# A change to a kernel

A Trainium2 kernel in raw Bass. Each change is traced through the code before it is run; then its result is given, and at the end why.

## The inputs

From the reference program:

~~~python
kernel_name = 'mk_recurrent_d1_jaxref_r4_0fa64e'
~~~

The reference program's inputs, by name, type and shape:

~~~text
L0_attn_x: float32 [8, 512, 256]
L0_attn_Wq: float32 [256, 256]
L0_attn_Wk: float32 [256, 256]
L0_attn_Wv: float32 [256, 256]
L0_attn_Wo: float32 [256, 256]
L0_attn_Wf: float32 [16, 256]
L0_attn_delta: float32 [16]
L0_attn_norm_weight: float32 [256]
L0_ffn_gate_w: float32 [8, 256]
L0_ffn_w_gate: float32 [8, 1024, 256]
L0_ffn_w_up: float32 [8, 1024, 256]
L0_ffn_w_down: float32 [8, 256, 1024]
~~~

## The kernel

This version passes the check below. Parts that the changes do not touch are left out, as marked.

~~~python
from contextlib import ExitStack
import numpy as np
import concourse.bass as bass
from concourse import mybir
ALU = mybir.AluOpType
ACT = mybir.ActivationFunctionType
AX = mybir.AxisListType
F32 = mybir.dt.float32
F32R = mybir.dt.float32r
I32 = mybir.dt.int32
U32 = mybir.dt.uint32
P = 128
B, N, D = 8, 512, 256
H, HD = 16, 16
E, I = 8, 1024
CAP = N // E * 2
TPB = N // P
NT = B * TPB
KD = D // P
NL = E + H
NLP = 32
HH = H // KD
# ... lines 23 to 26 left out
MI = I // P
# ... lines 28 to 31 left out
TOPK_ROUND = 8
def f32(ap):
    return ap.bitcast(F32)
def spread(ap, n):
    return ap.unsqueeze(len(ap.shape)).broadcast_to([*ap.shape, n])
def build(nc, x, w_attn, w_logit, delta, norm_w, w_experts, out):
    xn_dram = nc.dram_tensor("xn_dram", [B * N, D], F32, kind="Internal").ap()
    xt_dram = nc.dram_tensor("xt_dram", [B, P, KD * N], F32, kind="Internal").ap()
    qk_dram = nc.dram_tensor("qk_dram", [2, 2, 2, D, N], F32, kind="Internal").ap()
    lb_tiles = nc.dram_tensor("lb_tiles", [NT, H, P], F32, kind="Internal").ap()
    s_dram = nc.dram_tensor("s_dram", [B, P, TPB * D], F32, kind="Internal").ap()
    ffn_dram = nc.dram_tensor("ffn_dram", [B * N, D], F32, kind="Internal").ap()
    x_tiles = x.rearrange("(t p) d -> p t d", p=P)
    xn_tiles = xn_dram.rearrange("(t p) d -> p t d", p=P)
    with ExitStack() as whole:
        def sb_in(stack):
            return lambda name, shape, dt=F32: stack.enter_context(nc.sbuf_tensor(name, shape, dt))
        def ps_in(stack):
            return lambda name, shape: stack.enter_context(nc.psum_tensor(name, shape, F32))
        def sems_in(stack):
            def make(*names):
                made = [stack.enter_context(nc.semaphore(n)) for n in names]
                return made if len(made) > 1 else made[0]
            return make
        def pair_in(stack):
            make = sems_in(stack)
            return lambda name: [make(f"{name}0"), make(f"{name}1")]
        makers = (sb_in, ps_in, sems_in, pair_in)
        sb = sb_in(whole)
        d_out = sems_in(whole)("d_out")
# ... lines 62 to 70 stand in the diff
        exp_tot = sb("exp_tot", [P, KD, NT])
        block_mask = sb("block_mask", [P, G4, 2, HD])
        one_col = sb("one_col", [P, 1])
        v_pad = sb("v_pad", [P, TPB, HH, 3, HD])
        arena = sb("arena", [P, NT * D], F32R)
        fixed = (q_stacks(arena), v_pad, block_mask, one_col)
        qs1, xg, small = sb("qs1", [P, KD, N]), sb("xg", [P, TPB, D]), sb("small", [P, TPB * D])
        logits = qs1[:, :, :].rearrange("p k n -> p (k n)")[:, 0:NT * NL].rearrange("p (t n) -> p t n", n=NL)
        turned = (xg[:, :, :].rearrange("p t d -> p (t d)"), small)
        tri, ones = sb("tri", [P, P]), sb("ones", [P, P])
        head_rows = sb("head_rows", [H, KD, P])
        delta_row = sb("delta_row", [P, H])
        xt_stored = pair_in(whole)("xt_stored")
        normalise(nc, stage_of(makers), x_tiles, xn_tiles, xt_dram, w_attn, w_logit, delta, norm_w, ident, tri, ones,
                  head_rows, delta_row, logits, turned, xt_stored, attn_w, wo_r, arena, fixed)
        mixed(nc, stage_of(makers), x, out, xn_dram, xt_dram, qk_dram, lb_tiles, s_dram, ffn_dram, w_experts, d_out,
              ident, tri, ones, head_rows, delta_row, logits, qs1, xg, small, xt_stored, aff_t, top_val, top_at,
              neg_lb, exp_rest, exp_tot, attn_w, wo_r, topk, arena, fixed)
# ... lines 89 to 96 left out
def normalise(nc, stage, x_tiles, xn_tiles, xt_dram, w_attn, w_logit, delta, norm_w, ident, tri, ones, head_rows,
              delta_row, logits, turned, xt_stored, attn_w, wo_r, arena, fixed):
    stack, sb, ps, sem, pair = stage
    SHARED = range(3, B)
    SLOTS = 4
    KEPT = 2
    with stack:
# ... lines 104 to 117 left out
        t_ps = [ps(f"t_ps{s}", [P, KD, N]) for s in range(2)]
        l_ps = [ps(f"l_ps{s}", [P, 512]) for s in range(2)]
        lt_ps = [ps(f"lt_ps{s}", [P, 512]) for s in range(2)]
        x_in = [sem(f"x_in{b}") for b in range(B)]
        w_in, consts, setup = sem("w_in"), sem("consts"), sem("setup")
        w_hi, w_lo, wo_scaled = sem("w_hi"), sem("w_lo"), sem("wo_scaled")
        st, aggr, var_done, root, nw = sem("st"), sem("aggr"), sem("var_done"), sem("root"), sem("nw")
        xn_done = [sem(f"xn_done{b}") for b in range(B)]
        xn_stored = [sem(f"xn_stored{s}") for s in range(SLOTS)]
        t_done, t_read, kept_hi, kept_lo = pair("t_done"), pair("t_read"), sem("kept_hi"), sem("kept_lo")
# ... lines 128 to 130 left out
        with nc.Block() as block:
# ... lines 132 to 148 left out
            def _(pool):
                pool.memset(ident[:, :], 0.0).then_inc(consts, 1)
# ... lines 151 to 154 left out
                pool.affine_select(out=ident[:, :], in_=ident[:, :], compare_op=ALU.not_equal, fill=1.0,
# ... lines 156 to 176 left out
                def finish_root(g):
                    r = slice(g * 2 * TPB, (g + 1) * 2 * TPB)
                    pool.wait_ge(root, g + 1)
                    for k in range(2):
# ... lines 181 to 183 left out
                        pool.tensor_tensor(newton[:, r], rstd[:, r], rstd[:, r], ALU.mult).then_inc(nw, 1)
                        pool.wait_ge(nw, at + 1)
                        pool.tensor_tensor(newton[:, r], newton[:, r], var[:, r], ALU.mult).then_inc(nw, 1)
                        pool.wait_ge(nw, at + 2)
                        pool.tensor_scalar(newton[:, r], newton[:, r], -0.5, 1.5, ALU.mult, ALU.add).then_inc(nw, 1)
                        pool.wait_ge(nw, at + 3)
                        pool.tensor_tensor(rstd[:, r], rstd[:, r], newton[:, r], ALU.mult).then_inc(nw, 1)
                    pool.wait_ge(nw, 10 * g + 8)
                    pool.tensor_tensor(shift[:, r], rstd[:, r], mv[:, r, 0], ALU.mult).then_inc(nw, 1)
                    pool.wait_ge(nw, 10 * g + 9)
                    pool.tensor_scalar(shift[:, r], shift[:, r], -1.0, None, ALU.mult).then_inc(nw, 1)
# ... lines 195 to 200 left out
                for b in range(KEPT):
                    pool.wait_ge(kept_hi, b + 1)
                    pool.tensor_tensor(xt_at[b][:, LO, :, :], turned[b][:, :].rearrange("p (k n) -> p k n", k=KD),
                                       f32(xt_at[b][:, HI, :, :]), ALU.subtract).then_inc(kept_lo, 1)
                pool.wait_ge(w_hi, 2)
                for n in (1, 0, 2):
                    pool.tensor_tensor(attn_w[:, LO, n, :, :], w_raw[:, n, :, :], f32(attn_w[:, HI, n, :, :]),
                                       ALU.subtract).then_inc(w_lo, 1)
                pool.tensor_tensor(wo_r[:, LO, :, :], w_raw[:, 3, :, :], f32(wo_r[:, HI, :, :]),
                                   ALU.subtract).then_inc(w_lo, 1)
            @block.scalar
            def _(act):
# ... lines 213 to 216 left out
                def roots(g):
                    r = slice(g * 2 * TPB, (g + 1) * 2 * TPB)
                    act.wait_ge(var_done, g + 1)
                    act.activation(rstd[:, r], var[:, r], ACT.Abs_reciprocal_sqrt).then_inc(root, 1)
                def scaled(b):
# ... lines 222 to 226 left out
                    for t in range(TPB // parts(b)):
                        tile = b * TPB + t
                        ins = act.activation(xn[s][:, t, :], x_all[:, tile, :], ACT.Identity,
                                             scale=rstd[:, tile:tile + 1], bias=shift[:, tile:tile + 1])
                    ins.then_inc(xn_done[b], 1)
# ... lines 232 to 267 left out
            def _(dve):
# ... lines 269 to 272 left out
                def variances(g):
# ... lines 274 to 278 left out
                    dve.tensor_scalar(var[:, first:last], mv[:, first:last, 1], LN_EPS, None, ALU.add)\
                       .then_inc(var_done, 1)
                def scaled(b):
# ... lines 282 to 286 left out
                    for t in range(TPB // 2, TPB):
                        tile = b * TPB + t
                        ins = dve.tensor_scalar(xn[s][:, t, :], x_all[:, tile, :], mv[:, tile, 0:1],
                                                rstd[:, tile:tile + 1], ALU.subtract, ALU.mult)
                    ins.then_inc(xn_done[b], 1)
# ... lines 292 to 303 left out
                for g in range(3):
# ... lines 305 to 307 left out
                    if g == 1:
                        dve.wait_ge(w_in, 64)
                        for k in range(KD):
                            dve.tensor_scalar(w_raw[:, 3, k, :], w_raw[:, 3, k, :], norm_col[:, k:k + 1], None,
                                              ALU.mult).then_inc(wo_scaled, 1)
# ... lines 313 to 330 left out
            def _(pe):
                pe.wait_ge(consts, 8)
                def turn(b):
# ... lines 334 to 339 left out
                    for k in range(KD):
                        for t in range(TPB):
                            mm = pe.transpose(t_ps[s][:, k, t * P:(t + 1) * P], xn[b % SLOTS][:, t, k * P:(k + 1) * P],
                                              ident[:, :])
                    mm.then_inc(t_done[s], 1)
                def project(b):
# ... lines 346 to 349 left out
                    for k in range(KD):
                        for t in range(TPB):
                            at = slice(k * N + t * P, k * N + (t + 1) * P)
                            mm = pe.matmul(l_ps[s][t * NLP:(t + 1) * NLP, 0:P], wl[:, k, :], turned[s][:, at],
                                           start=(k == 0), stop=(k == KD - 1), skip_group_check=True)
                    mm.then_inc(l_done[s], 1)
                def turn_back(b):
# ... lines 357 to 360 left out
                    pe.transpose(lt_ps[s][:, 0:P], l_sb[s][:, :], ident[:, :]).then_inc(lt_done[s], 1)
# ... lines 362 to 369 left out
def top_step(dve, topk, n, aff_t, top_val, top_at):
    r, step = n // 3, n % 3
    at = slice(r * TOPK_ROUND, (r + 1) * TOPK_ROUND)
    if n:
        dve.wait_ge(topk, n)
    if step == 0:
        dve.max(top_val[:, at], aff_t[:, :]).then_inc(topk, 1)
    elif step == 1:
        dve.max_index(top_at[:, at], top_val[:, at], aff_t[:, :]).then_inc(topk, 1)
    else:
        dve.match_replace(aff_t[:, :], top_val[:, at], aff_t[:, :], -1.0).then_inc(topk, 1)
def mixed(nc, stage, x, out, xn_dram, xt_dram, qk_dram, lb_tiles, s_dram, ffn_dram, w_experts, d_out, ident, tri, ones,
          head_rows, delta_row, logits, qs1, xg, small, xt_stored, aff_t, top_val, top_at, neg_lb, exp_rest, exp_tot,
          attn_w, wo_r, topk, arena, fixed):
    stack, sb, ps, sem, pair = stage
# ... lines 385 to 389 left out
    HALVES = B // TPB
    STEPS = HALVES * MI
    AHEAD = 8
    TS, XS = B * SB, E * STEPS
    LAST = AHEAD + XS + 1
    GATE, UP, DOWN = 0, KD * P, 2 * KD * P
    ROUNDS = CAP // TOPK_ROUND
# ... lines 397 to 399 left out
    FIRST = [("k", 0, 0), ("k", 0, 1), ("q", 0, 0), ("q", 0, 1), ("v", 0, 0)]
# ... lines 401 to 405 left out
    SPECIAL = {("gate", 3): ("top", 0, 0), ("gate", 5): ("x", 0, 0)}
# ... lines 407 to 415 left out
    order = {job: n for n, job in enumerate(FIRST)}
    for u in range(LAST):
        for where in ("gate", "down"):
            if job_of(where, u):
                order[job_of(where, u)] = len(order)
    IQ = {("k", 0): 0, ("k", 1): 1, ("q", 0): 2, ("q", 1): 3}
    def piece(first, words):
        return f32(arena[:, first:first + words])
    def by_tile(ap):
        return ap.rearrange("p (t h) -> p t h", h=H)
    with stack:
        xt = x_pieces(arena)
        s_at = [piece(1024 * b, 1024) for b in range(B)]
        k_st = [sb(f"k_st{s}", [3 * PAIR, NPAIR, P], F32R) for s in range(2)]
# ... lines 430 to 436 stand in the diff
        dec_both = sb("dec_both", [P, 2, G4, P])
        dec = [dec_both[:, s, :, :] for s in range(2)]
        state, sq = (small[:, n * D:(n + 1) * D].rearrange("p (k n) -> p k n", k=KD) for n in range(2))
        s_sb = [small[:, n * D:(n + 1) * D] for n in range(2, 4)]
        e_row = sb("e_row", [P, KD, N])
        ot = sb("ot", [P, 2, KD, P], F32R)
        peak = sb("peak", [P, NT])
        tot_t = sb("tot_t", [H, NT])
        ms = sb("ms", [P, NT])
        ln_ms = sb("ln_ms", [P, NT])
        r0 = sb("r0", [P, NT])
        r1 = sb("r1", [P, NT])
        r2 = sb("r2", [P, NT])
        w_raw = [sb(f"w_raw{s}", [P, BW]) for s in range(2)]
        w_r = sb("w_r", [P, MI, 2, BW], F32R)
        xgt = sb("xgt", [P, 2, KD, B * CAP], F32R)
        sg = sb("sg", [P, 512])
        hid_r = [sb(f"hid_r{s}", [P, 2, 512], F32R) for s in range(2)]
        y_sb = sb("y_sb", [P, TPB, D])
        gate_all = sb("gate_all", [P, E, B])
        idx_all = sb("idx_all", [P, E, B], I32)
        batch_base = sb("batch_base", [P, B, E])
        f_at = [f32(w_r[:, b, :, :]).rearrange("p l n -> p (l n)")[:, 0:TPB * D] for b in range(B)]
        x_at = [t[:, :, :].rearrange("p a b -> p (a b)") for t in (qs[0], qs[1], lb_row[0], lb_row[1], k_f, xg)] \
# ... lines 461 to 467 stand in the diff
        lf, tot = c1, en
        lb = by_tile(sg[:, :])
        lbt = lb_row[1][:, TPB:2 * TPB, :]
        g_row = [e_row[:, :, :].rearrange("p k n -> p (k n)"), small[:, :]]
        g_ps = ps("g_ps", [P, 512])
        up_ps = [ps(f"up_ps{s}", [P, 512]) for s in range(2)]
        y_ps = ps("y_ps", [P, TPB, D])
        a_ps = ps("a_ps", [P, G4, P])
        o_ps = ps("o_ps", [P, 512])
        m_ps = ps("m_ps", [P, 512])
        o_both = o_ps[:, 0:D].rearrange("p (k n) -> p k n", k=KD)
# ... lines 479 to 485 stand in the diff
        xt_in, row_in, lb_in, masked = pair("xt_in"), sem("row_in"), pair("lb_in"), sem("masked")
        st_in, qk_out, qk_th, qk_hi, lo_done = pair("st_in"), pair("qk_out"), sem("qk_th"), sem("qk_hi"), sem("lo_done")
        e_done, a_done, a_read, av_done = sem("e_done"), sem("a_done"), sem("a_read"), sem("av_done")
        row_exp, qs_done, inter_done = sem("row_exp"), sem("qs_done"), sem("inter_done")
        s_step, s_done, o_sq, o_hi, o_lo = sem("s_step"), sem("s_done"), sem("o_sq"), sem("o_hi"), sem("o_lo")
        s_out = pair("s_out")
        zero_set, zeroed, base_set = sem("zero_set"), sem("zeroed"), sem("base_set")
        w_in, w_hi, w_lo = pair("w_in"), sem("w_hi"), sem("w_lo")
        gathered, x_hi, scattered, y_read = sem("gathered"), sem("x_hi"), sem("scattered"), sem("y_read")
        g_done, sg_done, t_done = sem("g_done"), sem("sg_done"), sem("t_done")
        up_done, h_done, hh_done, hl_done, dn_done = (sem("up_done"), sem("h_done"), sem("hh_done"),
                                                      sem("hl_done"), sem("dn_done"))
        r_step, x_in, s_in = sem("r_step"), sem("x_in"), sem("s_in")
        f_in, g2_done, c_step, o_done, o_out = sem("f_in"), sem("g2_done"), sem("c_step"), sem("o_done"), sem("o_out")
        f_in = [sem(f"f_in{b}") for b in range(B)]
        def block_of(u):
            m = u % SB - 2
            n = u // SB * MI + m
            return n if 0 <= m < MI and n < E * MI else None
        with nc.Block() as block:
            @block.sync
            def _(sp):
                def load_x(b):
# ... lines 509 to 511 left out
                    sp.wait_ge(m_done, order["v", b - 2, 1] + 1)
# ... lines 513 to 539 left out
                def load_stacks(ch):
# ... lines 541 to 546 left out
                    cols = slice(c * P, (c + 1) * P)
# ... lines 548 to 555 left out
                def store_s(ch):
                    sp.wait_ge(m_read, order["y", ch // TPB, ch % TPB] + 1)
                    c = ch % TPB
                    sp.dma_start(s_dram[ch // TPB, :, c * D:(c + 1) * D], s_sb[ch % 2]).then_inc(s_out[ch % 2], 16)
                def fetch_x(b):
                    sp.dma_start(x_at[b].rearrange("p (t d) -> p t d", t=TPB),
                                 x[b * N:(b + 1) * N, :].rearrange("(t p) d -> p t d", p=P)).then_inc(x_in, 16)
# ... lines 563 to 566 left out
                def fetch_f(b):
                    sp.dma_start(f_at[b].rearrange("p (t d) -> p t d", t=TPB),
                                 ffn_dram[b * N:(b + 1) * N, :].rearrange("(t p) d -> p t d", p=P)).then_inc(f_in[b], 16)
                def store_out(b):
                    sp.wait_ge(o_done, b + 1)
                    sp.dma_start(out[b * N:(b + 1) * N, :].rearrange("(t p) d -> p t d", p=P),
# ... lines 573 to 591 left out
                for u in range(LAST):
                    b, at = u // SB, u % SB
                    if u >= 1 and block_of(u - 1) is not None and block_of(u - 1) + 2 < E * MI:
# ... lines 595 to 599 left out
                    if u == TS - SB + 2:
                        sp.wait_ge(m_done, order["v", B - 1, 1] + 1)
# ... lines 602 to 611 left out
                    if u == TS:
# ... lines 613 to 617 left out
                        sp.wait_ge(m_done, order["x", E - 1, 3] + 1)
# ... lines 619 to 623 left out
                    if u == TS + 3:
                        fetch_s(B - 1)
                        sp.wait_ge(scattered, 16 * TPB * (2 * E - 1))
# ... lines 627 to 634 left out
                sp.wait_ge(scattered, 16 * TPB * 2 * E)
# ... lines 636 to 641 left out
            def _(pool):
                def mask(n):
                    pool.wait_ge(lb_in[n % 2], 16 * (n // 2 + 1))
                    pool.affine_select(out=lb_row[n % 2][:, :, :], in_=lb_row[n % 2][:, :, :], compare_op=ALU.is_ge, fill=MASKED,
                                       base=0, pattern=[[0, HH], [1, P]], channel_multiplier=-1).then_inc(masked, 1)
                def low(n):
                    pool.wait_ge(w_hi, n + 1)
                    pool.tensor_tensor(w_r[:, n % MI, LO, :], w_raw[n % 2][:, :], f32(w_r[:, n % MI, HI, :]),
                                       ALU.subtract).then_inc(w_lo, 1)
                def x_low(b):
                    pool.wait_ge(xt_hi, b - 1)
# ... lines 653 to 659 stand in the diff
                    if half == 1:
                        pool.wait_ge(m_done, order["x", e, 1] + 1)
                    elif e >= 1:
                        pool.wait_ge(m_done, order["x", e - 1, 3] + 1)
                    for t in range(TPB):
                        b = half * TPB + t
                        pool.indirect_dma_start(
                            out=xg[:, t, :], out_offset=None, in_=xn_dram[:, :],
                            in_offset=bass.IndirectOffsetOnAxis(ap=idx_all[:, e, b:b + 1], axis=0))\
                            .then_inc(gathered, 16)
                def scatter(n):
                    e, half = n // HALVES, n % HALVES
# ... lines 672 to 674 left out
                    for t in range(TPB):
                        b = half * TPB + t
                        pool.indirect_dma_start(
                            out=ffn_dram[:, :],
                            out_offset=bass.IndirectOffsetOnAxis(ap=idx_all[:, e, b:b + 1], axis=0),
                            in_=y_sb[:, t, :], in_offset=None, compute_op=ALU.add).then_inc(scattered, 16)
                pool.tensor_tensor(z, logits[:, :, E:NL], delta_row[:, :].unsqueeze(1).broadcast_to([P, NT, H]),
                                   ALU.add).then_inc(chain, 1)
                pool.iota(batch_base[:, :, :], pattern=[[N, B], [0, E]], base=0, channel_multiplier=0,
                          allow_small_or_imprecise_dtypes=True).then_inc(base_set, 1)
                def low_part(i):
                    which, m = (k_f, i) if i < 2 else (qs[0], i - 2)
                    pool.wait_ge(qk_hi, i + 1)
                    pool.tensor_tensor(qk_r[i % 2][:, LO, :], which[:, m, :], f32(qk_r[i % 2][:, HI, :]),
                                       ALU.subtract).then_inc(lo_done, 1)
                pool.wait_ge(a_step, 2)
                pool.tensor_scalar(u_sum, en, 1.0, None, ALU.add).then_inc(chain, 1)
                pool.wait_ge(chain, 2)
                pool.tensor_scalar(c1, u_sum, -1.0, None, ALU.add).then_inc(chain, 1)
                pool.wait_ge(chain, 3)
                pool.tensor_tensor(c1, en, c1, ALU.subtract).then_inc(chain, 1)
# ... lines 696 to 698 left out
                pool.tensor_tensor(c1, c1, ru, ALU.mult).then_inc(chain, 1)
                pool.tensor_tensor(z, z, ln_u, ALU.subtract).then_inc(chain, 1)
                pool.wait_ge(chain, 7)
                pool.tensor_tensor(lf, z, c1, ALU.subtract).then_inc(chain, 1)
# ... lines 703 to 705 left out
                pool.tensor_tensor(exp_rest[:, :, :], tot, lb, ALU.subtract).then_inc(chain, 1)
# ... lines 707 to 710 left out
                for u in range(LAST):
# ... lines 712 to 718 left out
                    if u % SB == SB - 1 and u // SB + 1 < E:
                        gather(u // SB + 1, 0)
                    if u % SB == MI and u // SB < E:
# ... lines 722 to 724 left out
                    if block_of(u) is not None:
                        low(block_of(u))
                scatter(2 * E - 1)
                pool.wait_ge(scattered, 16 * TPB * 2 * E)
            @block.scalar
            def _(act):
                def evacuate(job):
                    kind, b, m = job
                    n = order[job]
                    if kind in ("k", "q"):
                        act.wait_ge(m_done, n + 1)
                        act.activation(th[:, :], m_ps[:, :], ACT.Tanh, scale=0.5).then_inc(qk_th, 1)
                    elif kind == "v":
                        act.wait_ge(m_done, n + 1)
                        act.activation(v_pad[:, 2 * m:2 * m + 2, :, 0:3:2, :].rearrange("p c r s d -> p (c r) s d"),
                                       m_ps[:, :].rearrange("p (r s d) -> p r s d", s=2, d=HD), ACT.Copy)\
                           .then_inc(m_read, 1)
                    elif kind == "x":
                        half, kk = m // 2, m % 2
                        act.wait_ge(m_done, n + 1)
                        if b >= 1:
                            act.wait_ge(up_done, (b - 1) * STEPS + (half + 1) * MI)
                        act.activation(xgt[:, HI, kk, half * 512:(half + 1) * 512], m_ps[:, :], ACT.Copy)\
                           .then_inc(x_hi, 1)
                    elif kind == "y":
                        ch = b * TPB + m
                        act.wait_ge(m_done, n + 1)
                        if ch >= 2:
                            act.wait_ge(s_out[ch % 2], 16 * (ch // 2))
                        act.activation(s_sb[ch % 2], m_ps[:, 0:D], ACT.Copy)
                        act.activation(ms[:, ch:ch + 1], m_ps[:, D:D + 1], ACT.Copy).then_inc(m_read, 1)
                def split(job):
                    kind, b, m = job
                    if kind in ("k", "q"):
                        n = 4 * b + IQ[kind, m]
                        whole = k_f if kind == "k" else qs[b % 2]
                        act.wait_ge(m_read, order[job] + 1)
# ... lines 762 to 764 left out
                def decays(t):
# ... lines 766 to 769 left out
                    for j in range(G4):
                        h = g * G4 + j
                        ins = act.activation(dec[p][:, j, :], lb_row[t // 2 % 2][:, h % HH, :], ACT.Exp,
                                             bias=neg_lb[:, ch, h:h + 1])
                    ins.then_inc(e_done, 1)
# ... lines 775 to 777 left out
                def o_halves(ch):
                    act.wait_ge(av_done, NG * (ch + 1))
                    if ch >= 1:
                        act.wait_ge(m_done, order["y", (ch - 1) // TPB, (ch - 1) % TPB] + 1)
# ... lines 782 to 792 left out
                act.wait_ge(soft, 2)
                act.activation(aff, aff, ACT.Exp).then_inc(aff_exp, 1)
# ... lines 795 to 872 left out
            def _(dve):
                def evacuate(job):
                    kind, b, m = job
                    n = order[job]
                    if kind in ("k", "q"):
                        whole = k_f if kind == "k" else qs[b % 2]
                        dve.wait_ge(qk_th, 4 * b + IQ[kind, m] + 1)
                        dve.scalar_tensor_tensor(out=whole[:, m, :], in0=th[:, :], scalar=1.0, in1=m_ps[:, :],
                                                 op0=ALU.add, op1=ALU.mult).then_inc(m_read, 1)
                    elif kind == "kt":
                        dve.wait_ge(m_done, n + 1)
                        if b == 0 and m == 0:
                            dve.wait_ge(a_step, 10)
                        dve.scalar_tensor_tensor(
                            out=kd[:, :].rearrange("p (h d) -> p h d", h=H),
                            in0=m_ps[:, 0:D].rearrange("p (h d) -> p h d", h=H), scalar=0.5,
                            in1=spread(exp_rest[:, b * TPB + m, :], HD), op0=ALU.mult, op1=ALU.mult)\
                           .then_inc(m_read, 1)
                    elif kind == "u":
                        advance(b, m, n)
                    elif kind == "x":
                        half, kk = m // 2, m % 2
                        dst = slice(half * 512, (half + 1) * 512)
                        dve.wait_ge(x_hi, 4 * b + m + 1)
                        dve.tensor_tensor(xgt[:, LO, kk, dst], m_ps[:, :], f32(xgt[:, HI, kk, dst]), ALU.subtract)\
                           .then_inc(m_read, 1)
# ... lines 899 to 909 stand in the diff
                    at = 3 * b + c
                    dve.wait_ge(m_done, n + 1)
                    dve.wait_ge(inter_done, at)
                    if b == 0 and c == 0:
                        for s in range(2):
                            dve.wait_ge(xt_stored[s], 16 * (B // 2 - 1))
                    if c == 0:
                        dve.tensor_tensor(state, new, pairs, ALU.mult).then_inc(m_read, 1)
                        dve.sem_inc(s_done, 1)
                        return
                    dve.wait_ge(s_done, at)
                    for kk in range(KD):
                        ins = dve.scalar_tensor_tensor(
                            out=state[:, kk, :], in0=state[:, kk, :], scalar=exp_tot[:, kk, b * TPB + c:b * TPB + c + 1],
                            in1=new[:, kk, :], op0=ALU.mult, op1=ALU.add)
                    ins.then_inc(m_read, 1)
                    dve.wait_ge(m_read, n + 1)
                    dve.tensor_tensor(state, state, pairs, ALU.mult).then_inc(s_done, 1)
                def split(job):
                    kind, b, m = job
                    if kind in ("k", "q"):
                        n = 4 * b + IQ[kind, m]
                        whole = k_f if kind == "k" else qs[b % 2]
                        if b >= 1:
                            dve.wait_ge(qk_hi, n + 1)
                            dve.tensor_tensor(qk_r[n % 2][:, LO, :], whole[:, m, :], f32(qk_r[n % 2][:, HI, :]),
                                              ALU.subtract).then_inc(lo_done, 1)
                        if IQ[kind, m] == 3:
                            dve.wait_ge(row_exp, b + 1)
                            dve.wait_ge(lo_done, n + 1)
                            dve.scalar_tensor_tensor(out=qs[b % 2][:, :, :], in0=qs[b % 2][:, :, :], scalar=0.5, in1=e_row[:, :, :],
                                                     op0=ALU.mult, op1=ALU.mult).then_inc(qs_done, 1)
                def score(t):
                    p = t % 2
                    dve.wait_ge(a_done, t + 1)
                    dve.wait_ge(e_done, t + 1)
                    dve.scalar_tensor_tensor(out=dec[p], in0=a_ps[:, :, :], scalar=0.25, in1=dec[p],
                                             op0=ALU.mult, op1=ALU.mult).then_inc(a_read, 1)
                def gated(n):
                    e, half = n // HALVES, n % HALVES
# ... lines 950 to 956 stand in the diff
                        ins = dve.tensor_scalar(y_sb[:, t, :], y_ps[:, t, :], gate_all[:, e, b:b + 1], None, ALU.mult)
                        if t % 2 == 1:
                            ins.then_inc(y_read, 1)
                def combine(f):
                    if f == 0:
                        dve.wait_ge(x_in, 16 * B)
                        dve.wait_ge(s_in, 16 * B)
                    dve.wait_ge(g2_done, f + 1)
                    g, scales = g_row[f % 2], r2 if f < F_EARLY else r1
                    if f < F_EARLY:
                        dve.scalar_tensor_tensor(out=g, in0=g, scalar=1.0, in1=f_at[f],
                                                 op0=ALU.add, op1=ALU.mult).then_inc(c_step, 1)
                        dve.wait_ge(c_step, 2 * f + 1)
                    for t in range(TPB):
                        at = slice(t * D, (t + 1) * D)
                        tile = f * TPB + t
                        ins = dve.scalar_tensor_tensor(out=g[:, at], in0=g[:, at], scalar=scales[:, tile:tile + 1],
                                                       in1=s_at[f][:, at], op0=ALU.mult, op1=ALU.mult)
                    ins.then_inc(c_step, 1)
                    dve.wait_ge(c_step, f + min(f, F_EARLY - 1) + 2)
                    dve.tensor_tensor(x_at[f], g, x_at[f], ALU.add).then_inc(o_done, 1)
                def newton(step):
                    if step == 0:
                        dve.tensor_scalar(ms[:, :], ms[:, :], 1.0 / D, RMS_EPS, ALU.mult, ALU.add).then_inc(r_step, 1)
                        return
                    dve.wait_ge(r_step, 3)
                    dve.tensor_tensor(r1[:, :], r0[:, :], r0[:, :], ALU.mult).then_inc(r_step, 1)
                    dve.wait_ge(r_step, 4)
                    dve.tensor_tensor(r1[:, :], r1[:, :], ms[:, :], ALU.mult).then_inc(r_step, 1)
                    dve.wait_ge(r_step, 5)
                    dve.tensor_scalar(r1[:, :], r1[:, :], -0.5, 1.5, ALU.mult, ALU.add).then_inc(r_step, 1)
                    dve.wait_ge(r_step, 6)
                    dve.tensor_tensor(r1[:, :], r1[:, :], r0[:, :], ALU.mult).then_inc(r_step, 1)
                    dve.wait_ge(r_step, 7)
                    dve.tensor_scalar(r2[:, :], r1[:, :], 0.5, None, ALU.mult).then_inc(r_step, 1)
                    dve.wait_ge(r_step, 8)
                def search(first, rounds):
                    for n in range(3 * first, 3 * (first + rounds)):
                        top_step(dve, topk, n, aff_t, top_val, top_at)
                router = logits[:, :, 0:E]
                dve.tensor_reduce(peak[:, :], router, AX.X, ALU.max).then_inc(soft, 1)
                dve.wait_ge(soft, 1)
                dve.tensor_tensor(aff, router, spread(peak[:, :], E), ALU.subtract).then_inc(soft, 1)
                dve.wait_ge(aff_exp, 1)
                dve.tensor_reduce(peak[:, :], aff, AX.X, ALU.add).then_inc(soft, 1)
# ... lines 1002 to 1012 stand in the diff
                    search(done, rounds)
                    done += rounds
                    evacuate(job)
                search(done, BESIDE_JOB[-1])
                done += BESIDE_JOB[-1]
                for u in range(LAST):
                    n = u - AHEAD
                    first, second = job_of("gate", u), job_of("down", u)
                    if 0 <= n < XS:
                        dve.wait_ge(sg_done, n + 1)
                        dve.scalar_tensor_tensor(out=sg[:, :], in0=sg[:, :], scalar=1.0, in1=g_ps[:, :],
                                                 op0=ALU.add, op1=ALU.mult).then_inc(t_done, 1)
                    if first:
                        evacuate(first)
                    if 0 <= n < XS:
                        dve.wait_ge(up_done, n + 1)
                        dve.wait_ge(t_done, n + 1)
                        dve.tensor_tensor(up_ps[n % 2][:, :], sg[:, :], up_ps[n % 2][:, :], ALU.mult).then_inc(h_done, 1)
                    if u < TS:
                        score(u)
                    if first:
                        split(first)
                    if 0 <= n < XS:
                        dve.wait_ge(hh_done, n + 1)
                        dve.tensor_tensor(hid_r[n % 2][:, LO, :], up_ps[n % 2][:, :], f32(hid_r[n % 2][:, HI, :]),
                                          ALU.subtract).then_inc(hl_done, 1)
                    if u % NG == 0 and NG <= u <= TS:
                        dve.wait_ge(o_hi, u // NG)
                        dve.tensor_tensor(ot[:, LO, :, :], o_both, f32(ot[:, HI, :, :]), ALU.subtract).then_inc(o_lo, 1)
                    if u in BESIDE_STEP:
                        search(done, BESIDE_STEP[u])
# ... lines 1044 to 1050 stand in the diff
                        gated(n // MI - 1)
                    if second:
                        evacuate(second)
                        split(second)
                    if u == TS + 1:
                        dve.wait_ge(m_read, order["y", B - 1, TPB - 1] + 1)
                        newton(0)
                    if u == TS + 2:
                        newton(1)
                    if 0 <= u - TS - 5 < F_EARLY:
                        combine(u - TS - 5)
# ... lines 1062 to 1064 left out
            def _(pe):
                def make(job):
                    kind, b, m = job
                    n = order[job]
                    if n:
                        pe.wait_ge(m_read, n)
                    if kind in ("k", "q"):
# ... lines 1072 to 1074 left out
                        for j, (wp, xp) in enumerate(PASSES):
                            for kk in range(KD):
                                mm = pe.matmul(m_ps[:, :], attn_w[:, wp, sec, kk, m * P:(m + 1) * P], xt[b % 2][:, xp, kk, :],
                                               start=(j == 0 and kk == 0),
                                               stop=(j == len(PASSES) - 1 and kk == KD - 1))
                    elif kind == "v":
                        for c in range(2):
                            at = slice((2 * m + c) * P, (2 * m + c + 1) * P)
                            for j, (xp, wp) in enumerate(PASSES):
                                for kk in range(KD):
                                    mm = pe.matmul(m_ps[:, c * D:(c + 1) * D], xt[b % 2][:, xp, kk, at], attn_w[:, wp, 2, kk, :],
                                                   start=(c == 0 and j == 0 and kk == 0),
                                                   stop=(j == len(PASSES) - 1 and kk == KD - 1), skip_group_check=True)
                    elif kind == "kt":
                        for kk in range(KD):
                            mm = pe.transpose(m_ps[:, kk * P:(kk + 1) * P], k_f[:, kk, m * P:(m + 1) * P], ident[:, :])
                    elif kind == "u":
                        for kk in range(KD):
                            mm = pe.matmul(m_ps[:, kk * P:(kk + 1) * P], kd[:, kk * P:(kk + 1) * P],
                                           v_pad[:, m, kk * G4:(kk + 1) * G4, 0:3:2, :], start=True, stop=True)
                    elif kind == "x":
                        half, kk = m // 2, m % 2
                        pe.wait_ge(gathered, 16 * TPB * (2 * b + half + 1))
                        for t in range(TPB):
                            mm = pe.transpose(m_ps[:, t * P:(t + 1) * P], xg[:, t, kk * P:(kk + 1) * P], ident[:, :])
                    elif kind == "y":
                        pe.wait_ge(o_lo, b * TPB + m + 1)
                        for j, (xp, wp) in enumerate(PASSES):
                            for kk in range(KD):
                                pe.matmul(m_ps[:, 0:D], ot[:, xp, kk, :], wo_r[:, wp, kk, :], start=(j == 0 and kk == 0),
                                          stop=(j == len(PASSES) - 1 and kk == KD - 1))
                        for kk in range(KD):
                            mm = pe.matmul(m_ps[:, D:D + 1], sq[:, kk, :], one_col[:, :], start=(kk == 0),
# ... lines 1108 to 1115 stand in the diff
                    if g == 0:
                        pe.wait_ge(st_in[ch % 2], 16 * LOADS * (ch // 2 + 1))
                    if t >= 1:
                        pe.wait_ge(a_read, t)
                    for j in range(G4 // 2):
                        r = g * G4 // 2 + j
                        mm = pe.matmul(a_ps[:, 2 * j:2 * j + 2, :], k_st[ch % 2][:, r, :], q_st[ch % 2][:, r, :, :],
                                       start=(j == 0), stop=True, skip_group_check=True)
                    mm.then_inc(a_done, 1)
                def values(t):
                    ch, g, p = t // NG, t % NG, t % 2
                    b, c, kk, late = ch // TPB, ch % TPB, g // 2, g % 2
                    if g == 0:
                        pe.wait_ge(m_read, order["v", b, c // 2] + 1)
                        if ch >= 1:
                            pe.wait_ge(o_lo, ch)
                        if c >= 1:
                            pe.wait_ge(s_done, 3 * b + c)
                            pe.wait_ge(qs_done, b + 1)
                            for k in range(KD):
                                mm = pe.matmul(o_ps[:, k * P:(k + 1) * P], state[:, k, :],
                                               qs[b % 2][:, k, c * P:(c + 1) * P], start=(k == 0), stop=False,
                                               skip_group_check=True)
                            mm.then_inc(inter_done, 1)
                    pe.wait_ge(a_read, t + 1)
                    for j in range(G4):
                        pads = v_pad[:, c, kk * G4 + j, :, :].rearrange("p a d -> p (a d)")
                        mm = pe.matmul(o_ps[2 * HD * j:2 * HD * (j + 1), kk * P:(kk + 1) * P],
                                       pads[:, late * HD:late * HD + 2 * HD], dec[p][:, j, :],
                                       start=(c == 0 and late == 0), stop=(late == 1), skip_group_check=True)
                    mm.then_inc(av_done, 1)
                def gate_up(n, sec, bank):
                    half, m = n // MI % HALVES, n % MI
                    for j, (a, b) in enumerate(PASSES):
                        for k in range(KD):
                            at = sec + k * P
                            mm = pe.matmul(bank[:, :], w_r[:, m, a, at:at + P], xgt[:, b, k, half * 512:(half + 1) * 512],
                                           start=(j == 0 and k == 0), stop=(j == len(PASSES) - 1 and k == KD - 1))
                    return mm
                def gate(n):
                    e, half, m = n // STEPS, n // MI % HALVES, n % MI
                    if half == 0:
                        pe.wait_ge(w_lo, e * MI + m + 1)
                    if m == 0:
                        pe.wait_ge(m_read, order["x", e, 2 * half + 1] + 1)
# ... lines 1161 to 1167 left out
                def down(n):
                    p, m = n % 2, n % MI
                    pe.wait_ge(hl_done, n + 1)
                    for j in range(TPB):
                        if m == 0 and j % 2 == 0 and n >= MI:
                            pe.wait_ge(y_read, 2 * (n // MI - 1) + j // 2 + 1)
                        for q, (a, b) in enumerate(PASSES):
                            mm = pe.matmul(y_ps[:, j, :], hid_r[p][:, a, j * P:(j + 1) * P], w_r[:, m, b, DOWN:DOWN + D],
                                           start=(m == 0 and q == 0 and j % 2 == 0),
                                           stop=(m == MI - 1 and q == len(PASSES) - 1), skip_group_check=True)
                    mm.then_inc(dn_done, 1)
# ... lines 1179 to 1187 stand in the diff
                pe.wait_ge(chain, 8)
                pe.matmul(lb_ps[:, :], tri[:, :], flat, start=True, stop=True).then_inc(lb_summed, 1)
                pe.matmul(tot_ps, ones[:, :], flat, start=True, stop=True).then_inc(tot_summed, 1)
                for t in range(NT):
                    mm = pe.matmul(head_ps[0:H, t:t + 1], lf[:, t, :], ones[:, 0:1], start=True, stop=True)
                mm.then_inc(tot_summed, 1)
                make(FIRST[3])
                pe.wait_ge(a_step, 6)
                for k in range(KD):
                    mm = pe.matmul(head_ps[:, (k + 1) * NT:(k + 2) * NT], head_rows[:, k, :], tot_t[:, :],
                                   start=True, stop=True)
                mm.then_inc(head_tot, 1)
                for g in range(TPB):
                    mm = pe.transpose(lbt_ps[:, g * P:(g + 1) * P], lb[:, g * 8:(g + 1) * 8, :]
                                      .rearrange("p t h -> p (t h)"), ident[:, :])
                mm.then_inc(lb_turned, 1)
# ... lines 1204 to 1224 left out
def kernel(L0_attn_x, L0_attn_Wq, L0_attn_Wk, L0_attn_Wv, L0_attn_Wo, L0_attn_Wf, L0_attn_delta,
# ... lines 1226 to 1241 left out
    w_experts = np.stack([
        np.concatenate([blocks(L0_ffn_w_gate[e]), blocks(L0_ffn_w_up[e]),
                        np.asarray(L0_ffn_w_down[e]).T.reshape(MI, P, D)], 2) for e in range(E)], 0)
    arrays = {
        "x": np.asarray(L0_attn_x).reshape(B * N, D),
# ... lines 1247 to 1256 left out
    out = nc.dram_tensor("out", (B * N, D), F32, kind="ExternalOutput").ap()
    build(nc, out=out, **aps)
    result = run_bass_kernel_spmd(nc, [arrays], core_ids=[0])
    return result.results[0]["out"].reshape(B, N, D)
~~~

## The check

Each version is built for the chip and then run in the instruction-level simulator with its race detector on. The run must end, and the outputs must be finite and agree with the reference within bounds. A version can fail by a data race, a semaphore race, a deadlock, NaN or inf, wrong values, a read of memory that it has not written, or a refusal by the build. The simulator fills memory that was never written with NaN and refuses most reads of bytes that still belong to an earlier tile.

## Change 1, to the kernel above

~~~diff
--- before.py
+++ after.py
@@ -62,9 +62,9 @@
         ident = sb("ident", [P, P])
         wo_r = sb("wo_r", [P, 2, KD, D], F32R)
         attn_w = sb("attn_w", [P, 2, 3, KD, D], F32R)
-        aff_t = sb("aff_t", [B * E, N])
-        top_val = sb("top_val", [B * E, CAP])
-        top_at = sb("top_at", [B * E, CAP], U32)
+        aff_t = sb("aff_t", [2 * B * E, N // 2])
+        top_val = sb("top_val", [2 * B * E, CAP])
+        top_at = sb("top_at", [2 * B * E, CAP], U32)
         topk = sems_in(whole)("topk")
         neg_lb = sb("neg_lb", [P, NT, H])
         exp_rest = sb("exp_rest", [P, NT, H])
@@ -430,7 +430,8 @@
         qs = [sb("qs0", [P, KD, N]), qs1]
         qk_r = [sb(f"qk_r{s}", [P, 2, N], F32R) for s in range(2)]
         lb_row = [sb(f"lb_row{s}", [P, HH, P]) for s in range(2)]
-        top_idx = sb("top_idx", [B * E, CAP])
+        top_idx = sb("top_idx", [2 * B * E, CAP])
+        top_rev = sb("top_rev", [2 * B * E, CAP])
         k_f = sb("k_f", [P, KD, N])
         th = sb("th", [P, N])
         kd = sb("kd", [P, D])
@@ -461,7 +462,9 @@
             + [dec_both[:, :, :, :].rearrange("p a b c -> p (a b c)"),
                v_pad[:, :, :, :, :].rearrange("p a b c d -> p (a b c d)")[:, 0:TPB * D]]
         aff = qs1[:, :, :].rearrange("p k n -> p (k n)")[:, NT * NL:NT * (NL + E)].rearrange("p (t e) -> p t e", e=E)
-        aff_c = kd[:, :].rearrange("p (c b e) -> p c b e", c=TPB, b=B)
+        aff_c = kd[:, :].rearrange("p (c h b e) -> p h b c e", c=2, h=2, b=B)
+        late, best, apart, near, val_a, val_b, at_a, at_b = (qs1[:, 0, n * B * E:(n + 1) * B * E]
+                                                             .rearrange("p (b e) -> p b e", b=B) for n in range(8))
         z, en, u_sum, ln_u = (by_tile(lb_row[n // 2][:, n % 2 * 4:n % 2 * 4 + 4, :].rearrange("p a b -> p (a b)"))
                               for n in range(4))
         c1, ru = (by_tile(dec[n].rearrange("p a b -> p (a b)")) for n in range(2))
@@ -479,7 +482,7 @@
         aff_ps, lb_ps = up_ps
         tot_ps, lbt_ps = (y_ps[:, 2 * n:2 * n + 2, :].rearrange("p t d -> p (t d)") for n in range(2))
         head_ps = g_ps
-        m_done, m_read = sem("m_done"), sem("m_read")
+        m_done, m_read, merge = sem("m_done"), sem("m_read"), sem("merge")
         soft, aff_exp, aff_turned = sem("soft"), sem("aff_exp"), sem("aff_turned")
         chain, a_step, lb_summed, tot_summed = sem("chain"), sem("a_step"), sem("lb_summed"), sem("tot_summed")
         head_tot, lb_turned, xt_hi, xt_lo = sem("head_tot"), sem("lb_turned"), sem("xt_hi"), sem("xt_lo")
@@ -653,7 +656,7 @@
                     pool.tensor_tensor(xt[b % 2][:, LO, :, :], f32(xt[b % 2][:, LO, :, :]), f32(xt[b % 2][:, HI, :, :]),
                                        ALU.subtract).then_inc(xt_lo, 1)
                 def gather(e, half):
-                    pool.wait_ge(m_read, order["top", 0, 0] + 1)
+                    pool.wait_ge(topk, 3 * ROUNDS + 2)
                     if e == 0 and half == 0:
                         for s in range(2):
                             pool.wait_ge(xt_stored[s], 16 * (B // 2 - 1))
@@ -899,11 +902,20 @@
                     elif kind == "top":
                         dve.wait_ge(m_done, n + 1)
                         dve.wait_ge(base_set, 1)
-                        dve.tensor_scalar(gate_all[:, :, :].rearrange("p e b -> p b e"),
-                                          m_ps[:, 0:B * E].rearrange("p (b e) -> p b e", b=B), 0.5, None, ALU.mult)
-                        dve.tensor_tensor(idx_all[:, :, :].rearrange("p e b -> p b e"),
-                                          m_ps[:, B * E:2 * B * E].rearrange("p (b e) -> p b e", b=B),
-                                          batch_base[:, :, :], ALU.add).then_inc(m_read, 1)
+                        dve.tensor_copy(qs1[:, 0, 4 * B * E:8 * B * E], m_ps[:, 0:4 * B * E]).then_inc(m_read, 1)
+                        dve.wait_ge(m_read, n + 1)
+                        dve.tensor_tensor(late, val_b, val_a, ALU.is_gt).then_inc(merge, 1)
+                        dve.scalar_tensor_tensor(out=apart, in0=at_b, scalar=float(N // 2), in1=at_a,
+                                                 op0=ALU.add, op1=ALU.subtract).then_inc(merge, 1)
+                        dve.tensor_tensor(near, at_a, batch_base[:, :, :], ALU.add).then_inc(merge, 1)
+                        dve.tensor_tensor(best, val_a, val_b, ALU.max).then_inc(merge, 1)
+                        dve.wait_ge(merge, 2)
+                        dve.tensor_tensor(apart, late, apart, ALU.mult).then_inc(merge, 1)
+                        dve.wait_ge(merge, 4)
+                        dve.tensor_scalar(gate_all[:, :, :].rearrange("p e b -> p b e"), best, 0.5, None, ALU.mult)
+                        dve.wait_ge(merge, 5)
+                        dve.tensor_tensor(idx_all[:, :, :].rearrange("p e b -> p b e"), near, apart, ALU.add)\
+                           .then_inc(topk, 1)
                 def advance(b, c, n):
                     pairs = block_mask[:, :, :, :].rearrange("p j s d -> p (j s d)").unsqueeze(1).broadcast_to([P, KD, P])
                     new = m_ps[:, 0:D].rearrange("p (k n) -> p k n", k=KD)
@@ -950,7 +962,7 @@
                     dve.wait_ge(dn_done, (n + 1) * MI)
                     if n == 0:
                         dve.wait_ge(zeroed, 16 * B)
-                        dve.wait_ge(m_read, order["top", 0, 0] + 1)
+                        dve.wait_ge(topk, 3 * ROUNDS + 2)
                     dve.wait_ge(scattered, 16 * TPB * n)
                     for t in range(TPB):
                         b = half * TPB + t
@@ -1002,11 +1014,14 @@
                 dve.wait_ge(soft, 3)
                 dve.reciprocal(peak[:, :], peak[:, :]).then_inc(soft, 1)
                 dve.wait_ge(soft, 4)
-                dve.tensor_tensor(aff_c.rearrange("p c b e -> p b c e"), aff.rearrange("p (b c) e -> p b c e", c=TPB),
-                                  spread(peak[:, :].rearrange("p (b c) -> p b c", c=TPB), E), ALU.mult).then_inc(soft, 1)
+                for h in range(2):
+                    c = slice(2 * h, 2 * h + 2)
+                    ins = dve.tensor_tensor(aff_c[:, h, :, :, :], aff.rearrange("p (b c) e -> p b c e", c=TPB)[:, :, c, :],
+                                            spread(peak[:, :].rearrange("p (b c) -> p b c", c=TPB)[:, :, c], E), ALU.mult)
+                ins.then_inc(soft, 1)
                 evacuate(FIRST[0])
                 dve.wait_ge(aff_turned, 1)
-                dve.tensor_copy(aff_t[:, :], aff_ps[0:B * E, :]).then_inc(soft, 1)
+                dve.tensor_copy(aff_t[:, :], aff_ps[:, 0:N // 2]).then_inc(soft, 1)
                 dve.wait_ge(soft, 6)
                 done = 0
                 for job, rounds in zip(FIRST[1:], BESIDE_JOB):
@@ -1044,7 +1059,11 @@
                         done += BESIDE_STEP[u]
                         if done == ROUNDS:
                             dve.wait_ge(topk, 3 * ROUNDS)
-                            dve.tensor_copy(top_idx[:, :], top_at[:, :]).then_inc(topk, 1)
+                            low, high = slice(0, B * E), slice(B * E, 2 * B * E)
+                            dve.tensor_copy(top_idx[low, :], top_at[low, :])
+                            dve.tensor_copy(top_rev[low, :], top_val[low, :])
+                            dve.tensor_copy(top_idx[high, :], top_at[high, ::-1])
+                            dve.tensor_copy(top_rev[high, :], top_val[high, ::-1]).then_inc(topk, 1)
                     if u == 2:
                         split(FIRST[3])
                     if n >= MI and n % MI == 0:
@@ -1108,8 +1127,8 @@
                                            stop=(kk == KD - 1))
                     elif kind == "top":
                         pe.wait_ge(topk, 3 * ROUNDS + 1)
-                        pe.transpose(m_ps[:, 0:B * E], top_val[:, :], ident[0:B * E, 0:B * E])
-                        mm = pe.transpose(m_ps[:, B * E:2 * B * E], top_idx[:, :], ident[0:B * E, 0:B * E])
+                        pe.transpose(m_ps[:, 0:P], top_rev[:, :], ident[:, :])
+                        mm = pe.transpose(m_ps[:, P:2 * P], top_idx[:, :], ident[:, :])
                     mm.then_inc(m_done, 1)
                 def scores(t):
                     ch, g = t // NG, t % NG
@@ -1179,9 +1198,8 @@
                 flat = lf.rearrange("p t h -> p (t h)")
                 make(FIRST[0])
                 pe.wait_ge(soft, 5)
-                for c in range(TPB):
-                    mm = pe.transpose(aff_ps[0:B * E, c * P:(c + 1) * P], aff_c[:, c, :, :].rearrange("p b e -> p (b e)"),
-                                      ident[:, :])
+                for c in range(2):
+                    mm = pe.transpose(aff_ps[:, c * P:(c + 1) * P], kd[:, c * P:(c + 1) * P], ident[:, :])
                 mm.then_inc(aff_turned, 1)
                 make(FIRST[1])
                 make(FIRST[2])
~~~

### Trace

1. Hunks in order.
- `aff_t` becomes [128, 256], `top_val` and `top_at` [128, 128]; B*E = 64, CAP = 128, ROUNDS = 16.
- `top_idx` becomes [128, 128]; new SBUF `top_rev` [128, 128].
- `aff_c` is re-viewed as `p h b c e` on `kd`; eight views `late` to `at_b` of 64 columns each on `qs1[:, 0, 0:512]`.
- New semaphore `merge`.
- `gather` waits `topk` ≥ 50 in place of `m_read`.
- VectorE "top": a copy from `m_ps` into `qs1`, seven merge instructions, `topk` incremented last.
- `gated` waits `topk` ≥ 50.
- `aff_c` is written by two instructions, `soft` on the second.
- `aff_t` is copied from `aff_ps[:, 0:256]`.
- Four copies, two reversed, `topk` on the last.
- TensorE "top" transposes `top_rev` and `top_idx` into `m_ps[:, 0:256]`.
- Two transposes of `kd` into `aff_ps`.

2. Space. Per partition `aff_t` shrinks from 2048 to 1024 bytes and `top_rev` adds 512; the others keep 512. Net −512 bytes.

3. Layout. The `kd` column is c*128 + h*64 + b*8 + e and holds tile 2h + c of batch b. Transpose c puts that on partition h*64 + b*8 + e, column c*128 + p. The token is (2h + c)*128 + p = h*256 + column. So partitions 0–63 hold tokens 0–255 and partitions 64–127 tokens 256–511. The offset `float(N // 2)` = 256 on `at_b` matches. All 256 columns of `aff_ps` that are copied get written by the two transposes.

4. Merge values. Each row yields 128 of 256 values in descending order. After the transpose, `m_ps` columns 0–63 hold the low half at rank k, 64–127 the high half at rank 127−k, 128–191 and 192–255 the matching indices. The copy lands on views 4 to 7: `val_a`, `val_b`, `at_a`, `at_b`, in that order. For two descending lists, max(A[k], B[127−k]) over k is the top 128 of the union. `idx = at_a + base + late*(at_b + 256 − at_a)` picks the right token; each row picks a distinct one, so the scatter indices stay unique. All numbers stay below 4096, exact in fp32. The arithmetic holds.

5. `topk` count. 3*16 = 48 steps; the copies wait for 48 and make 49; TensorE waits `3 * ROUNDS + 1` = 49; the `idx_all` instruction makes 50, which `gather` and `gated` wait for. All increments come from VectorE in queue order, so each value has one meaning.

6. `merge` count. `late` 1, `apart` 2, `near` 3, `best` 4, second `apart` 5. The second `apart` reads `late` and `apart` after `wait_ge(merge, 2)`; the gate reads `best` after 4; `idx_all` reads `near` and `apart` after 5. The reads of the copied views follow `wait_ge(m_read, n + 1)`. Each same-engine read-after-write has its wait, as the Trainium skill's "VectorE: DVE Perf Modes" requires.

7. Operands. The merge instructions use 128 partitions starting at 0, all in SBUF; the copy has one PSUM input. The `[:, h]` slices leave three free dims on `aff_c`, `aff` and `spread`. The reversed copies start input and output both at partition 64, the input with a last step of −1; the Trainium skill's "SBUF — State Buffer" records a VectorE read with a backward row step, and does not say whether the builder takes `::-1`. This stays a possible refusal.

8. Do the new views share bytes with anything live? `logits` is `qs1` flat 0:768 and `aff` is 768:1024, so views 0:512 overlay `logits`. GpSimd's read `pool.tensor_tensor(z, logits[:, :, E:NL], ...)` is ordered before "top": TensorE waits `pe.wait_ge(chain, 8)` earlier, and VectorE waits `m_done`. The router reads are VectorE's own, and its later `dve.wait_ge(soft, 3)` covers them. That alias closes.

9. The second alias: `qs = [sb("qs0", ...), qs1]`, so `qs[1][:, 0, :]` is exactly the scratch. "top" sits at `("gate", 3)`. VectorE writes `whole[:, m, :]` with `whole = qs[b % 2]` for the job ("q", 1, 0). If that job came before gate 3, q would be destroyed. TS = B*SB with `score(u)` for u < TS, and `values` splits g into `g // 2, g % 2` over KD = 2, so NG = 4, TS = 32*4 = 128, SB = 16. Batch 0 spans u = 0 to 15. Jobs before "top" are FIRST plus slots gate 0, down 0, gate 1, down 1, gate 2, down 2. `job_of` and its table are in left-out lines 397–415, so which job takes which slot is not shown.

10. What the printed lines do bound: batch 0 still needs ("v", 0, 1) by chunk 2, ("kt", 0, 0) and ("u", 0, 0) before `values` at c = 1 (u about 4 onward, `s_done` ≥ 1). `split(FIRST[3])` at u == 2 scales only `qs[0]`. Batch 1's k job overwrites the single `k_f`, which the "kt" transposes of batch 0 still read, and IQ orders q after both k jobs, with `qk_th` counted 4*b + IQ + 1. So ("q", 1, 0) follows ("k", 1, 0) and ("k", 1, 1), which must follow batch 0's "kt" jobs on those columns, c = 0 to 2, each alternating with a "u" job through the single `kd`. That is ("v",0,1), five or more kt/u jobs and two k jobs, eight before ("q", 1, 0), against six slots before gate 3. So q of batch 1 comes after "top".

11. The reverse hazard: ("q", 1, 0) overwrites the scratch that the `idx_all` instruction reads. Both are VectorE instructions. A semaphore path is present if a gather precedes it: `topk` 50, `gathered`, TensorE's ("x", 0, 0) at gate 5, `m_done`, `qk_th`. With the count of step 10, q falls after gate 5, so the write is ordered by that chain. Later readers of `qs[1]` follow that write.

12. The earlier `m_read`. It now fires after the copy out of `m_ps`, the only read of that bank, so the next TensorE job may write it safely. The removed waits on `m_read` guarded `idx_all` and `gate_all`; both are replaced by `topk` ≥ 50. `gate_all` carries no increment but precedes the incrementing instruction on the same queue, as in the old form, and its reader `gated` waits for 50. Deadlock needs TensorE "top" before the search ends; that order is unchanged.

13. Unsignalled instructions. The h = 0 write of `kd` and the first three copies rely on the increment of the last instruction of a strict-FIFO queue, which the Trainium skill's "PSUM — Partial Sum Buffer" states for VectorE; they write disjoint bytes. Both `aff_c` writes follow `wait_ge(soft, 4)`, and `soft` still reaches 5 and 6.

14. Weighing. No certain fault appears. The riskiest access is the scratch in `qs1[:, 0, :]`, closed by the job ordering of steps 10 and 11 and by `pool.wait_ge(topk, 3 * ROUNDS + 2)` ahead of the gather chain. A refusal of the reversed slice is the remaining possibility. The forecast is a pass.

Verdict before the run: it passes the check (chance of passing: 77 in 100).

### Result

The version passed the check.

## Why change 1 passed

A near version failed with a data race:

~~~text
PsumBankConflict: PSUM bank conflict (core 0): PE WRITE(m_ps) and the earlier PE WRITE(m_ps) both use PSUM bank 7, partitions 0-31, and nothing orders them: the earlier instruction is PE instruction #245 and engine PE is only synchronized with PE instructions through #244. PSUM collision: two Tensor Engine matmuls from different row tiles (stationary operands at SBUF partitions 0 and 64, tiling mode 64x128) write the same PSUM bank quadrant (partitions 0-127 and 0-127) without ordering. The PE array runs different row tiles of one tiling mode concurrently; on trn2 this is NRT error 1004 (PSUM_COLLISION) at 4 or more fp32 columns per matmul and silently wrong sums at 1-2 columns.
[cut]
~~~

From that version to this one:

~~~diff
--- before.py
+++ after.py
@@ -1062,4 +1062,5 @@
                             low, high = slice(0, B * E), slice(B * E, 2 * B * E)
                             dve.tensor_copy(top_idx[low, :], top_at[low, :])
+                            dve.tensor_copy(top_rev[low, :], top_val[low, :])
                             dve.tensor_copy(top_idx[high, :], top_at[high, ::-1])
                             dve.tensor_copy(top_rev[high, :], top_val[high, ::-1]).then_inc(topk, 1)
@@ -1127,7 +1128,6 @@
                     elif kind == "top":
                         pe.wait_ge(topk, 3 * ROUNDS + 1)
-                        low, high = slice(0, B * E), slice(B * E, 2 * B * E)
-                        for n, (half, part) in enumerate(((top_val, low), (top_rev, high), (top_idx, low), (top_idx, high))):
-                            mm = pe.transpose(m_ps[:, n * B * E:(n + 1) * B * E], half[part, :], ident[part, part])
+                        pe.transpose(m_ps[:, 0:P], top_rev[:, :], ident[:, :])
+                        mm = pe.transpose(m_ps[:, P:2 * P], top_idx[:, :], ident[:, :])
                     mm.then_inc(m_done, 1)
                 def scores(t):
~~~

The change spreads the top-k search over 128 partitions, so the "top" job must transpose rows from partitions 0–63 and 64–127 into one PSUM bank, `m_ps`. The near version issued four transposes, `half[part, :]` with `ident[part, part]`, alternating `low` and `high`. The message reports stationary operands at SBUF partitions 0 and 64, tiling mode 64x128, both writing `m_ps` in bank 7, with PE #245 unordered; those start partitions are those of a `low` and a `high` transpose, and these lines are the only TensorE lines that differ between the two versions. Disjoint columns do not help. The message states the rule: different row tiles of one tiling mode run concurrently, so unordered writes to one bank quadrant collide, and trn2 raises error 1004 at 4 or more fp32 columns per matmul; each transpose here wrote 64.

The passing version adds `dve.tensor_copy(top_rev[low, :], top_val[low, :])`, so all 128 partitions of `top_rev` are written before `topk` reaches 49. Then `pe.transpose(m_ps[:, 0:P], top_rev[:, :], ident[:, :])` and the `top_idx` transpose each span 128 partitions from 0, one row tile. The columns match the near version: values in 0–127, indices in 128–255. The original kernel also put two transposes into `m_ps`; both started at partition 0 with `ident[0:B * E, 0:B * E]`, the same row tile. A chip run of this version: not run.

The trace in hindsight. The forecast was right, but the trace never tested the two TensorE writes into `m_ps` for a row-tile conflict, the risk the near version shows; steps 1 and 4 treated them as layout. One inference is false: step 11 says that the count of step 10 puts q after gate 5. Steps 3 to 6 recount: token h*256 + column, `topk` 48, 49, 50, `merge` 1 to 5, indices at most 7*512 + 511 = 4095. Steps 9 to 11 rested on the left-out `job_of`, SB and NG; the job order was inferred, and the count of step 10 does not place q after gate 5: ten slots precede gate 5, "top" takes one, and eight jobs in the other nine leave room for ("q", 1, 0) at down 4. The semaphore chain of step 11 is therefore not established by the printed lines. The pass settles, for builder and simulator, the `::-1` slice of step 7 and the `qs1` alias.

To carry over. When a change widens data across SBUF partitions 0–63 and 64–127 and transposes it into one PSUM bank, check the start partition and height of each TensorE operand. Unsynchronised writes from different row tiles of one tiling mode collide in a bank quadrant even at disjoint columns.
